# A change to a kernel

A Trainium2 kernel in raw Bass. Each change is traced through the code before it is run; then its result is given, and at the end why.

## The inputs

From the reference program:

~~~python
kernel_name = 'mk_metaformer_d2_conv_nchw128_r4_430bcb'
~~~

The reference program's inputs, by name, type and shape:

~~~text
x: float32 [8, 32, 16, 16]
L0_conv_freq_weights: float32 [32]
L0_conv_wq: float32 [32, 32]
L0_conv_bq: float32 [32]
L0_conv_wk: float32 [32, 32]
L0_conv_bk: float32 [32]
L0_conv_wv: float32 [32, 32]
L0_conv_bv: float32 [32]
L0_conv_wo: float32 [32, 32]
L0_conv_bo: float32 [32]
L0_ffn_ffn_w1: float32 [33, 19, 32, 128]
L0_ffn_ffn_b1: float32 [33, 19, 128]
L0_ffn_ffn_w2: float32 [33, 19, 128, 32]
L0_ffn_ffn_b2: float32 [33, 19, 32]
L0_ffn_wq: float32 [33, 19, 32, 32]
L0_ffn_wk: float32 [33, 19, 32, 32]
L0_ffn_wv: float32 [33, 19, 32, 32]
L0_ffn_wo: float32 [33, 19, 32, 32]
L0_ffn_attn_mask: bool [33, 19]
L0_ffn_ffn_mask: bool [33, 19]
L1_conv_w_off: float32 [54, 32, 3, 3]
L1_conv_b_off: float32 [54]
L1_conv_w: float32 [32, 32, 3, 3]
L1_conv_b: float32 [32]
L1_conv_gamma: float32 [32]
L1_conv_beta: float32 [32]
L1_ffn_gate_w: float32 [16, 32]
L1_ffn_gate_b: float32 [16]
L1_ffn_weight1: float32 [16, 33, 128]
L1_ffn_weight2: float32 [16, 129, 32]
~~~

## The kernel

This version passes the check below. Parts that the changes do not touch are left out, as marked.

~~~python
import concourse.bass as bass
from concourse import mybir
from contextlib import ExitStack
import numpy as np
B, C, H, W = 8, 32, 16, 16
N = H * W
P = 128
BP = P // C
J = B // BP
F = J * N
NH = N // P
STEPS, OPS = 33, 19
HID = 128
DG, K = 2, 3
TAPS = K * K
CG = C // DG
GK = DG * TAPS
# ... lines 18 to 26 stand in the diff
WINBANK = (5, 1)
WROWS = 8
SROWS = 4
NSTART = H + 1
MID = (SROWS - 1) / 2
SBLK = 2 * W
KBG = TAPS * BP * DG
# ... lines 34 to 41 stand in the diff
XROWS = SROWS + H + 4
K3 = 3
f32 = mybir.dt.float32
i32 = mybir.dt.int32
u32 = mybir.dt.uint32
ALU = mybir.AluOpType
ACT = mybir.ActivationFunctionType
AX = mybir.AxisListType
def constants():
# ... lines 51 to 53 left out
    cols["center"] = np.eye(P) - cols["mean"]
# ... lines 55 to 78 left out
def step_codes():
    return np.broadcast_to(4 * np.arange(STEPS)[None, :] - NONE, (OPS, STEPS)).astype(np.float32)
class Chain:
    def __init__(self, eng, sem):
        self.eng, self.sem, self.n = eng, sem, 0
# ... lines 84 to 87 left out
def metaformer_kernel(nc, a, out):
# ... lines 89 to 91 left out
    def sb(name, shape, dt=f32):
        return ctx.enter_context(nc.sbuf_tensor(name, shape, dt))
    sems = {}
    def sem(name):
        if name not in sems:
            sems[name] = ctx.enter_context(nc.semaphore(name))
        return sems[name]
    with ctx:
        cst = sb("cst", [P, NCST])
        NFIRST = CA["eps"][1]
        def const(name):
            return cst[:, CA[name][0]:CA[name][1]]
        ident, meanm, center, fold, ones, repl = (
            const(n) for n in ("ident", "mean", "center", "fold", "ones", "repl"))
        zero = cst[:, CA["base"][1] - 1:CA["base"][1]]
# ... lines 107 to 112 stand in the diff
        a4s = sb("a4s", [P, 4, C])
        a4t = sb("a4t", [P, 4, P])
        r4 = sb("r4", [P, 4, P])
        acol = sb("acol", [P, 4])
        bvrow = sb("bvrow", [P, C])
        q_sb = sb("q_sb", [P, F])
        k_sb = sb("k_sb", [P, F])
        v_sb = sb("v_sb", [P, J * NH, P])
        negmax = sb("negmax", [P, B, NH])
        att = sb("att", [P, F])
        masks = sb("masks", [OPS, 2, STEPS], i32)
        codes = sb("codes", [OPS, STEPS])
        table = sb("table", [OPS, 2, STEPS + TPAD])
        nexts_op = sb("nexts_op", [OPS, STEPS + 1], i32)
        nexts = sb("nexts", [1, OPS * (STEPS + 1)], i32)
        top = sb("top", [1, 8])
        topi = sb("topi", [1, 8], u32)
        rs4 = sb("rs4", [P, 4, C])
        w1 = sb("w1", [P, 2, HID])
        w2b1 = sb("w2b1", [HID, 2, C + 1])
        b2 = sb("b2", [P, 2])
# ... lines 134 to 142 left out
        xwin = sb("xwin", [P, J, XROWS, W])
# ... lines 144 to 158 left out
        probs = smatT[:, :, :, :, :].rearrange("p r k g n -> p (r k g n)")[:, 0:4 * F].rearrange(
            "p (r h m) -> p r h m", r=4, h=NH)
        probsT = early[:, 0:B * F].rearrange("p (r h m) -> p r h m", r=B, h=NH)
        relu = smatT[:, :, :, :, :].rearrange("p r k g n -> p (r k g n)")[:, 0:BP * F].rearrange(
# ... lines 163 to 166 left out
        bn = sb("bn", [P, 9])
# ... lines 168 to 179 left out
        rest = sb("rest", [P, N])
        pm = sb("pm", [P, N])
        pmT = sb("pmT", [P, NH, P])
        ut = sb("ut", [P, J * NH, P])
        pooled = sb("pooled", [P, E, BP, J])
        stacked = sb("stacked", [P, E // BP, BP, B])
        hid = sb("hid", [HID, E * B])
        eo = sb("eo", [P, BP, C])
        eoT = sb("eoT", [P, C])
# ... lines 189 to 195 stand in the diff
        for n in ATT:
            sem("r_" + n)
        loop_sems = range(sem(LOOP[0]).num, sem("r_" + ATT[-1]).num + 1)
        assert len(loop_sems) == len(LOOP) + len(ATT)
        for n in ("l_pick", "go_pe", "go_act", "go_sp", "clear_pe", "clear_act"):
            sem(n)
        load_sems = []
        for p in range(2):
            first = sem("l_w1_%d" % p).num
            sem("l_w2_%d" % p)
            sem("l_b2_%d" % p)
            load_sems.append(range(first, sem("l_attn_w_%d" % p).num + 1))
            assert len(load_sems[p]) == 4
        block = ctx.enter_context(nc.Block())
        def dr(name):
            return a[name]
        def every_pair(ap):
            return ap.unsqueeze(0).broadcast_to([BP, *ap.shape])
# ... lines 214 to 216 left out
        def att_pe(pe, px, weights, u_half=None, clock=None):
            S = lambda n: sem(px + n)
            wq_, wk_, wv_, wo_ = weights
            def project(bank, w, j):
                nc.tensor.matmul(ps[:, bank, 0:N], w, u[:, j * N:(j + 1) * N], start=True, stop=True).then_inc(S("proj"), 1)
            def scores(ts):
                for h in range(NH):
                    for t in ts:
                        j, bp = t // BP, t % BP
                        rows, q0 = slice(C * bp, C * bp + C), j * N + h * P
# ... lines 227 to 270 left out
            else:
                for bank, w in ((0, wq_), (2, wk_)):
                    nc.tensor.matmul(ps[:, bank, :], w, u[:, :], start=True, stop=True).then_inc(S("proj"), 1)
# ... lines 274 to 311 left out
        def att_act(act, px, bk):
# ... lines 313 to 330 left out
            def reciprocals(j):
                half = slice(j * N, j * N + N)
                act.wait_ge(S("su"), j + 1)
                total = ps[:, 4, 0:N] if j and px == "a_" else ps[:, 2, half]
                nc.scalar.activation(rstd[:, half], total, ACT.Ln).then_inc(S("ln"), 1)
                act.wait_ge(S("ln"), j + 1)
                nc.scalar.activation(rstd[:, half], rstd[:, half], ACT.Exp, scale=-1.0).then_inc(S("re"), 1)
# ... lines 338 to 348 left out
        def table_step(link, t):
            am, fm_ = masks[:, 0, :], masks[:, 1, :]
            t0, t1 = table[:, 0, :], table[:, 1, :]
            if t == 0:
                link.eng.wait_ge(sem("ld_m"), 48)
                link(nc.vector.memset(table[:, :, STEPS:], 0.0))
                link(nc.vector.tensor_tensor(t1[:, 0:STEPS], am, fm_, ALU.max))
                link(nc.vector.scalar_tensor_tensor(out=t0[:, 0:STEPS], in0=am, scalar=2.0, in1=codes[:, :],
                                                    op0=ALU.mult, op1=ALU.add))
            elif t == 1:
                link(nc.vector.tensor_tensor(t0[:, 0:STEPS], t0[:, 0:STEPS], fm_, ALU.add))
                link(nc.vector.tensor_tensor(t0[:, 0:STEPS], t0[:, 0:STEPS], t1[:, 0:STEPS], ALU.mult))
            elif t < 5:
                for n in (2 * (t - 2), 2 * (t - 2) + 1):
                    d, (src_, dst) = 1 << n, ((t0, t1) if n % 2 == 0 else (t1, t0))
                    link(nc.vector.tensor_tensor(dst[:, 0:STEPS], src_[:, 0:STEPS], src_[:, d:d + STEPS], ALU.min))
            elif t == 5:
                nc.vector.tensor_scalar(nexts_op[:, :], t0[:, 0:STEPS + 1], float(NONE), None,
                                        ALU.add).then_inc(sem("table_op"), 1)
        def att_dve(dve, px, bq, bv, between=None):
            S = lambda n: sem(px + n)
            def queries(j, count):
                half = slice(j * N, j * N + N)
                dve.wait_ge(S("proj"), count)
                nc.vector.tensor_scalar(q_sb[:, half], ps[:, 0, 0:N] if halves else ps[:, 0, half], bq, QSCALE,
                                        ALU.add, ALU.mult).then_inc(S("q"), 1)
# ... lines 375 to 382 left out
            def attended(j):
                half = slice(j * N, j * N + N)
                dve.wait_ge(S("av"), j + 1)
                dve.wait_ge(S("re"), j + 1)
                nc.vector.tensor_tensor(att[:, half], ps[:, 3 if j else 7, 0:N], rstd[:, half],
                                        ALU.mult).then_inc(S("att"), 1)
            halves = px == "a_"
            queries(0, 1)
            if between:
                between()
# ... lines 393 to 400 left out
            else:
                nc.vector.tensor_tensor(v_sb[:, :, :].rearrange("p i (g c) -> p (i g) c", c=C),
                                        ps[:, 7, :].rearrange("p (i c) -> p i c", c=C),
                                        bv.unsqueeze(1).broadcast_to([P, J * NH * BP, C]),
                                        ALU.add).then_inc(S("v"), 1)
# ... lines 406 to 411 left out
            attended(0)
            attended(1)
        def keep_clock(n, bank, weights=meanm, data=cst[:, 0:N]):
            for _ in range(n):
                nc.tensor.matmul(ps[:, bank, 0:N], weights, data, start=True, stop=True)
        def keep_long(n, bank):
            for _ in range(n):
                nc.tensor.matmul(ps[:, bank, :], meanm, cst[:, 0:2 * N], start=True, stop=True)
# ... lines 420 to 431 stand in the diff
                nc.tensor.matmul(ps[:, VBANK[j], 0:N], meanm, sq[:, j * N:(j + 1) * N],
                                 start=True, stop=True).then_inc(sem("norm_var"), 1)
            keep_clock(fills, bank)
        def norm_act(act, i, eps, shift=0.0):
            for j in range(J):
                act.wait_ge(sem("norm_c"), J * (i - 1) + j + 1)
                nc.scalar.activation(sq[:, j * N:(j + 1) * N], ps[:, CBANK[j], 0:N], ACT.Square, bias=shift).then_inc(sem("norm_sq"), 1)
            for j in range(J):
                half = slice(j * N, j * N + N)
                act.wait_ge(sem("norm_var"), J * (i - 1) + j + 1)
                nc.scalar.activation(rstd[:, half], ps[:, VBANK[j], 0:N], ACT.Ln, bias=eps).then_inc(sem("norm_ln"), 1)
                act.wait_ge(sem("norm_ln"), J * (i - 1) + j + 1)
                nc.scalar.activation(rstd[:, half], rstd[:, half], ACT.Exp, scale=-0.5).then_inc(sem("norm_rstd"), 1)
        def norm_dve(dve, i, j):
            dve.wait_ge(sem("norm_rstd"), J * (i - 1) + j + 1)
            return ps[:, CBANK[j], 0:N], rstd[:, j * N:(j + 1) * N]
        def recurrent(eng, body):
            cur = eng.alloc_register("cur")
            op = eng.alloc_register("op")
# ... lines 451 to 460 stand in the diff
                eng.reg_add(at, at, cur)
                ati = eng.snap(at, min_val=0, max_val=OPS * (STEPS + 1) - 1)
                eng.load(code, nexts[0:1, bass.ds(ati, 1)])
                eng.reg_alu(cur, code, 2, ALU.logical_shift_right)
# ... lines 465 to 504 stand in the diff
                    sem("l_w1_%d" % p), 16)
# ... lines 506 to 522 stand in the diff
                pe.sem_clear(sem("clear_pe"))
            def attention(self, pe, wi, p):
# ... lines 525 to 532 stand in the diff
                for g in range(BP):
                    rows = slice(C * g, C * g + C)
                    nc.tensor.matmul(ps[:, g, :], w1[rows, p, :], u[rows, :],
                                     start=True, stop=True).then_inc(sem("l_hid"), 1)
                pe.wait_ge(sem("l_w2_%d" % p), 16)
                pe.wait_ge(sem("l_b2_%d" % p), 16)
                pe.wait_ge(sem("l_rc"), 1)
                nc.tensor.matmul(ps[0:1, 5, 0:C], rcol[:, :], w2, start=True, stop=False)
                nc.tensor.matmul(ps[0:1, 5, 0:C], b2[0:C, p:p + 1], ident[0:C, 0:C],
                                 start=False, stop=True).then_inc(sem("l_col"), 1)
                for g in range(BP):
                    pe.wait_ge(sem("l_relu_dve" if g % 2 else "l_relu_act"), g // 2 + 1)
                    last = nc.tensor.matmul(ps[C * g:C * g + C, 4, :], w2, relu[:, g, :],
# ... lines 546 to 570 stand in the diff
                for g in (0, 2):
                    act.wait_ge(sem("l_hid"), g + 1)
# ... lines 573 to 590 stand in the diff
                for g in range(BP):
                    rows = slice(C * g, C * g + C)
                    last = nc.vector.tensor_copy(r4[rows, :, rows], rs4[rows, :, :])
                last.then_inc(sem("r_w"), 1)
                att_dve(dve, "r_", zero, None)
# ... lines 596 to 602 stand in the diff
                    nc.vector.tensor_scalar(relu[:, g, :], ps[:, g, :], w2b1[:, p, C:C + 1], 0.0,
                                            ALU.add, ALU.max).then_inc(sem("l_relu_dve"), 1)
# ... lines 605 to 641 stand in the diff
            link(nc.vector.max_index(topi[:, :], top[:, :], ps[0:1, 5, 0:OPS]))
            dve.sem_inc(sem("go_sp"), 1)
            dve.sem_inc(sem("go_pe"), 1)
            dve.sem_inc(sem("go_act"), 1)
        def by_fit(eng, fit_run, wide_run):
            eng.wait_ge(sem("c_fit"), 1)
            fits = eng.alloc_register("fits")
            eng.load(fits, fiti[0:1, 0:1])
            with eng.If_cmp(fits, 0, "IS_NE"):
                fit_run(eng)
            with eng.If_cmp(fits, 0, "IS_EQ"):
# ... lines 653 to 687 left out
        def relu_later(act, jh):
            act.wait_ge(sem("p_ax"), jh)
            nc.scalar.activation(tx[:, jh, :, :], tx[:, jh, :, :], ACT.Relu, bias=1.0, scale=-1.0).then_inc(sem("p_tx"), 1)
        def sigmoid_mask(dve, link, jh):
            dve.wait_ge(sem("c_me"), jh + 1)
            m = msk[:, jh, :]
            link(nc.vector.tensor_scalar(m, m, 1.0, None, ALU.add))
            link(nc.vector.reciprocal(m, m))
        def row_weights(dve, jh):
# ... lines 697 to 700 left out
            nc.vector.scalar_tensor_tensor(out=ty[:, jh, :, :], in0=disty[:, jh, :, :], scalar=-1.0 if jh else 1.0,
                                           in1=msk[:, jh, :].unsqueeze(2).broadcast_to([P, KBG, SROWS]),
                                           op0=ALU.mult, op1=ALU.mult).then_inc(sem("s_ty"), 1)
        def tent_y(act):
# ... lines 705 to 708 left out
            nc.scalar.activation(d, d, ACT.Relu, bias=1.0, scale=-1.0).then_inc(sem("s_ay"), 1)
# ... lines 710 to 712 left out
        def relu_x(act):
            act.wait_ge(sem("s_ax"), 1)
            nc.scalar.activation(tx[:, 0, :, :], distx[:, :, :], ACT.Relu, bias=1.0, scale=-1.0).then_inc(sem("s_tx"), 1)
        def window_transposes(jh, bank, part=range(12)):
            j, t0 = jh // NH, -SROWS if jh % NH == 0 else 5
            for i in part:
                t = t0 + i
                n = 2 * SROWS if t + SROWS < NSTART else SROWS
                rows = xwin[:, j, SROWS + t:SROWS + t + n, :].rearrange("p r c -> p (r c)")
                last = nc.tensor.transpose(ps[0:n * W, bank + i // 4, (i % 4) * P:(i % 4 + 1) * P], rows, ident)
            return last
        def keep_windows(copy, jh, bank, done):
            got = ps[:, bank:bank + 3, :].rearrange("p b (s x) -> p (b s) x", x=P)
            for g in range(DG):
                rows, chans = slice(64 * g, 64 * g + 64), slice(CG * g, CG * g + CG)
# ... lines 728 to 736 left out
        def step_weights(n, part=slice(0, K3)):
            jh, ki = n // K, n % K
            count = part.stop - part.start
            us = slice(BP * DG * (K * ki + part.start), BP * DG * (K * ki + part.stop))
            shape = [P, count * BP * DG, SROWS, W]
            return nc.vector.tensor_tensor(
                smat[:, n % 3, BP * part.start:BP * part.stop, :].rearrange("p u (g r c) -> p (u g) r c", g=DG, c=W),
                ty[:, jh, us, :].unsqueeze(3).broadcast_to(shape), tx[:, jh, us, :].unsqueeze(2).broadcast_to(shape),
                ALU.mult)
# ... lines 746 to 765 left out
        def fit_act(act):
# ... lines 767 to 772 left out
            for n in range(NSTEP):
# ... lines 774 to 777 left out
                bank = 3 * (n % 2)
                nc.scalar.activation(smatT[:, n % 2, :, :, :].rearrange("p k g n -> p (k g n)"),
                                     ps[:, bank:bank + 3, :].rearrange("p b n -> p (b n)"),
# ... lines 781 to 790 left out
        def fit_pe(pe):
            def transposes(n):
                bank = 3 * (n % 2)
# ... lines 794 to 797 left out
                for u in range(K * BP):
                    if n == 0 and u % BP == 0:
                        pe.wait_ge(sem("f_w0"), u // BP + 1)
                    last = nc.tensor.transpose(ps[:, bank + u // BP, (u % BP) * P:(u % BP + 1) * P],
                                               smat[:, n % 3, u, :], ident)
                last.then_inc(sem("f_tr"), 1)
            def products(n):
# ... lines 805 to 809 left out
                for blk in range(P // SBLK):
                    cols = slice(blk * SBLK, (blk + 1) * SBLK)
# ... lines 812 to 826 left out
            keep_clock(2, 0)
# ... lines 828 to 837 left out
        def wide_dve(dve):
# ... lines 839 to 845 left out
            for jh in range(J * NH):
                o = om[:, jh, 0, :].rearrange("p (k b g) -> p k b g", b=BP, g=DG)
                link(nc.vector.tensor_tensor(
                    o, o, const("widen").rearrange("p (k g) -> p k g", g=DG).unsqueeze(2).broadcast_to([P, TAPS, BP, DG]),
                    ALU.add))
# ... lines 851 to 855 left out
            for n, (jh, ki, g, w_) in enumerate(WIDE):
                if n % WJH == 0:
                    if jh:
                        sigmoid_mask(dve, link, jh)
                    for w in range(2):
# ... lines 861 to 866 left out
                        link(nc.vector.tensor_tensor(tyw[:, w, jh, :, :], distw[:, w, :, :],
                                                     msk[:, jh, :].unsqueeze(2).broadcast_to(shape), ALU.mult))
# ... lines 869 to 872 left out
                us = slice(K * BP * ki, K * BP * (ki + 1))
# ... lines 874 to 876 left out
                nc.vector.tensor_tensor(smat[:, n % 3, :, :].rearrange("p u (r c) -> p u r c", c=W),
                                        rows.unsqueeze(3).broadcast_to(shape), colw.unsqueeze(2).broadcast_to(shape),
                                        ALU.mult).then_inc(sem("w_w"), 1)
# ... lines 880 to 882 left out
        def wide_act(act):
# ... lines 884 to 893 left out
            for n, (jh, ki, g, w_) in enumerate(WIDE):
                if n % WJH == 0:
                    for w in range(2):
# ... lines 897 to 900 left out
                        nc.scalar.activation(d, d, ACT.Relu, bias=1.0, scale=-1.0).then_inc(sem("w_ay"), 1)
# ... lines 902 to 907 left out
        def wide_pe(pe):
            pe.wait_ge(sem("f_xta"), DG * (J * NH - 1))
            for j in range(J):
                for w in range(2):
                    last = nc.tensor.transpose(
                        ps[:, 2 + j, w * P:(w + 1) * P],
                        xwin[:, j, XTOP + WROWS * w:XTOP + WROWS * w + WROWS, :].rearrange("p r c -> p (r c)"), ident)
# ... lines 915 to 949 left out
        def _(sp):
            for j in range(J):
                sp.dma_start(x[:, j * N:(j + 1) * N], dr("x")[:, j * N:(j + 1) * N]).then_inc(sem("ld_x%d" % j), 16)
            sp.dma_start(a4[:, :, :], every_pair(dr("L0_conv_w4"))).then_inc(sem("ld_a"), 16)
            sp.dma_start(acol[:, :], every_pair(dr("L0_conv_col"))).then_inc(sem("ld_a"), 16)
            sp.dma_start(bvrow[:, :], dr("L0_conv_bv").partition_broadcast(P)).then_inc(sem("ld_a"), 16)
            sp.dma_start(masks[:, 0, :], dr("L0_ffn_attn_mask")).then_inc(sem("ld_m"), 16)
            sp.dma_start(masks[:, 1, :], dr("L0_ffn_ffn_mask")).then_inc(sem("ld_m"), 16)
            sp.dma_start(codes[:, :], dr("codes")).then_inc(sem("ld_m"), 16)
            sp.wait_ge(sem("table_op"), 1)
            sp.dma_start(nexts[0:1, :].rearrange("a (o s) -> a o s", o=OPS), nexts_op[:, :]).then_inc(sem("table"), 16)
            sp.wait_ge(sem("table"), 16)
            recurrent(sp, SPBody())
            for j in range(J):
                half = slice(j * N, j * N + N)
                sp.wait_ge(sem("out_ready"), j + 1)
                sp.dma_start(out[:, half], fin[:, half]).then_inc(sem("stored"), 16)
            sp.wait_ge(sem("stored"), 16 * J)
        @block.gpsimd
        def _(pool):
# ... lines 970 to 974 left out
            pool.dma_start(woff_n[:, :], dr("L1_conv_w_off").rearrange("o c a b -> o (c a b)")).then_inc(sem("ld_c"), 16)
            pool.dma_start(wc_n[:, :], dr("L1_conv_w").rearrange("o c a b -> o (c a b)")).then_inc(sem("ld_c"), 16)
            pool.dma_start(gw_n[:, :], dr("L1_ffn_gate_w")).then_inc(sem("ld_c"), 16)
            pool.dma_start(boff[:, :], dr("L1_conv_b_off").partition_broadcast(P)).then_inc(sem("ld_c"), 16)
            pool.dma_start(ccol[:, :], every_pair(dr("L1_conv_col"))).then_inc(sem("ld_d"), 16)
            pool.dma_start(gb[:, :], dr("L1_ffn_gate_b").rearrange("(e k) -> e k", k=1).unsqueeze(1).broadcast_to(
                [E, B, 1])).then_inc(sem("ld_d"), 16)
            w1_ = dr("L1_ffn_weight1").rearrange("(q g) d h -> g d q h", g=BP)
            for g in range(BP):
                pool.dma_start(ew1[C * g:C * g + C, :, :], w1_[g, 0:C, :, :]).then_inc(sem("ld_d"), 16)
            pool.dma_start(eb1[:, :], dr("L1_ffn_weight1")[:, C, :]).then_inc(sem("ld_d"), 16)
            w2_ = dr("L1_ffn_weight2").rearrange("e h o -> h e o")
            pool.dma_start(ew2[:, :, :], w2_[0:HID, :, :]).then_inc(sem("ld_d"), 16)
            pool.dma_start(eb2[:, :], dr("L1_ffn_weight2")[:, HID, :]).then_inc(sem("ld_d"), 16)
            pool.wait_ge(sem("b_u"), 3)
            nc.gpsimd.memset(xwin[:, :, 0:XTOP, :], 0.0).then_inc(sem("zero_x"), 1)
            nc.gpsimd.memset(xwin[:, :, XTOP + H:, :], 0.0).then_inc(sem("zero_x"), 1)
            nc.gpsimd.memset(xt[:, :, :, :, :], 0.0).then_inc(sem("zero_x"), 1)
            for g in range(DG):
                other = slice(CG * (1 - g), CG * (1 - g) + CG)
                nc.gpsimd.memset(xtw[:, :, g, :, :, other], 0.0).then_inc(sem("zero_x"), 1)
            tents_pool(pool)
        @block.scalar
        def _(act):
            act.dma_start(cst[:, 0:NFIRST], dr("cst")[:, 0:NFIRST]).then_inc(sem("ld_norm"), 16)
            act.dma_start(cst[:, NFIRST:], dr("cst")[:, NFIRST:]).then_inc(sem("ld_cst"), 16)
# ... lines 1001 to 1008 left out
            for g in range(BP):
                rows = slice(C * g, C * g + C)
# ... lines 1011 to 1020 left out
            def exp_mask(jh):
                act.wait_ge(sem("c_oms"), jh + 1)
                nc.scalar.activation(msk[:, jh, :], om[:, jh, 2, :], ACT.Exp, scale=-1.0).then_inc(sem("c_me"), 1)
# ... lines 1024 to 1040 left out
            link(nc.scalar.activation(bn[:, 2:3], ps[:, 1, 0:1], ACT.Ln, bias=eps5))
            nc.scalar.activation(bn[:, 3:4], bn[:, 2:3], ACT.Exp, scale=-0.5).then_inc(sem("c_rs"), 1)
            act.wait_ge(sem("c_stat"), 4)
            norm_act(act, 4, eps5, bn[:, 8:9])
# ... lines 1045 to 1052 left out
        def _(pe):
            pe.wait_ge(sem("warm"), 1)
            keep_clock(3, 5, sq[:, 0:P], sq[:, 0:N])
            pe.wait_ge(sem("ld_norm"), 16)
            norm_pe(pe, 1, lambda j: (sem("ld_x%d" % j), 16), 2)
# ... lines 1058 to 1062 left out
                    nc.tensor.transpose(ps[0:C, 2, tap * OCH:(tap + 1) * OCH].rearrange("c (t k g) -> c t g k", t=3, g=DG),
                                        woff_n[:, tap::TAPS], ident[0:OCH, 0:OCH])
                for tap in range(TAPS):
                    nc.tensor.transpose(ps[0:C, 3, tap * C:(tap + 1) * C], wc_n[:, tap::TAPS], ident[0:C, 0:C])
                nc.tensor.transpose(ps[0:C, 4, 0:E], gw_n[:, :], ident[0:E, 0:E]).then_inc(sem("c_w"), 1)
            att_pe(pe, "a_", [a4t[:, n, :] for n in range(4)], "a_u", keep_clock)
            norm_pe(pe, 2, lambda j: (sem("a_x"), j + 1), 2)
            pe.wait_ge(sem("b_u"), 1)
            nc.tensor.matmul(ps[0:1, 5, 0:C], u[0:C, 0:1], ident[0:C, 0:C], start=True, stop=True).then_inc(sem("b_col"), 1)
# ... lines 1072 to 1080 stand in the diff
                ki, kj = tap // K, tap % K
                to, frm, n = max(0, 1 - kj), max(0, kj - 1), W - abs(kj - 1)
                for bp in range(BP):
                    rows = slice(C * bp, C * bp + C)
                    for j in range(J):
                        o = ps[OPAD * j:OPAD * j + OPAD, bp, 0:N].rearrange("o (r c) -> o r c", c=W)
                        last = nc.tensor.matmul(o[:, :, to:to + n], woff[rows, tap, :],
                                                xwin[rows, j, XTOP - 1 + ki:XTOP - 1 + ki + H, frm:frm + n],
# ... lines 1089 to 1106 left out
            keep_clock(2, 4)
            pe.wait_ge(sem("f_xtd"), DG)
            window_transposes(3, WINBANK[1]).then_inc(sem("c_xt"), 1)
            keep_clock(4, 4)
            def to_end():
                keep_clock(4, 4)
# ... lines 1113 to 1115 left out
                nc.tensor.matmul(ps[:, 1, 0:1], fold, bn[:, 1:2], start=True, stop=True).then_inc(sem("c_fold"), 1)
                keep_clock(5, 4)
                def shift():
                    pe.wait_ge(sem("c_stat"), 3)
                    nc.tensor.matmul(ps[:, 5, 0:1], center, bn[:, 7:8], start=True, stop=True).then_inc(sem("c_fold"), 1)
                norm_pe(pe, 4, lambda j: (sem("c_xn"), j + 1), 2, 4, shift)
# ... lines 1122 to 1138 left out
                keep_clock(2, 4)
# ... lines 1140 to 1143 left out
                keep_clock(1, 4)
# ... lines 1145 to 1151 left out
                keep_clock(1, 1)
# ... lines 1153 to 1167 left out
                keep_clock(1, 1)
# ... lines 1169 to 1180 left out
        def _(dve):
            nc.vector.memset(sq[:, 0:N], 0.0).then_inc(sem("warm"), 1)
            link = Chain(dve, sem("d_main"))
            def weights_of_1():
# ... lines 1185 to 1188 left out
                for g in range(BP):
                    rows = slice(C * g, C * g + C)
# ... lines 1191 to 1193 left out
            for j in range(J):
                centered, scale = norm_dve(dve, 1, j)
                nc.vector.scalar_tensor_tensor(out=u[:, j * N:(j + 1) * N], in0=centered, scalar=acol[:, 0:1], in1=scale,
                                               op0=ALU.mult, op1=ALU.mult).then_inc(sem("a_u"), 1)
# ... lines 1198 to 1202 left out
            for j in range(J):
                half = slice(j * N, j * N + N)
                dve.wait_ge(sem("a_wo"), j + 1)
                nc.vector.scalar_tensor_tensor(out=x[:, half], in0=ps[:, j, 0:N], scalar=acol[:, 3:4], in1=x[:, half],
                                               op0=ALU.add, op1=ALU.add).then_inc(sem("a_x"), 1)
            centered, scale = norm_dve(dve, 2, 0)
            for cols in (FIRST, REST):
                nc.vector.tensor_tensor(u[:, cols], centered[:, cols], scale[:, cols], ALU.mult).then_inc(sem("b_u"), 1)
            dve.wait_ge(sem("b_col"), 1)
# ... lines 1212 to 1219 stand in the diff
                for j in range(J):
                    last = nc.vector.tensor_copy(gwt[C * g:C * g + C, j, :, g, j], ps[0:C, 4, 0:E])
            last.then_inc(sem("c_wd"), 1)
            nc.vector.tensor_copy(ebcol[:, :].rearrange("p (e b) -> p e b", b=B),
# ... lines 1224 to 1230 stand in the diff
            for bp in (1, 3):
                dve.wait_ge(sem("c_omc"), bp + 1)
                nc.vector.tensor_copy(omc[:, bp, :], ps[:, bp, 0:N]).then_inc(sem("c_omd"), 1)
            def offsets(jh):
                j, h = jh // NH, jh % NH
                dve.wait_ge(sem("c_om"), h + 1)
                got = ps[:, OMBANK[h], :].rearrange("p (b j o) -> p b j o", b=BP, j=J)[:, :, j, :]
                nc.vector.tensor_tensor(om[:, jh, :, :].rearrange("p t (k b g) -> p b (t k) g", b=BP, g=DG),
                                        got[:, :, 0:OCH].rearrange("p b (x g) -> p b x g", g=DG),
                                        offb[:, :].rearrange("p (x g) -> p x g", g=DG).unsqueeze(1).broadcast_to(
                                            [P, BP, OCH // DG, DG]),
                                        ALU.add).then_inc(sem("c_oms"), 1)
# ... lines 1243 to 1257 left out
            first_weights(slice(0, 1))
# ... lines 1259 to 1261 left out
            first_weights(slice(1, 2))
            first_weights(slice(2, K3))
# ... lines 1264 to 1266 left out
            link(nc.vector.bn_stats(stats[:, :], ps[:, 7, :]))
            nc.vector.bn_aggr(agg[:, :], stats[:, :]).then_inc(sem("c_stat"), 1)
            dve.wait_ge(sem("c_fold"), 1)
            link(nc.vector.tensor_tensor(bn[:, 0:1], agg[:, 0:1], ps[:, 0, 0:1], ALU.subtract))
            nc.vector.scalar_tensor_tensor(out=bn[:, 1:2], in0=bn[:, 0:1], scalar=bn[:, 0:1], in1=agg[:, 1:2],
                                           op0=ALU.mult, op1=ALU.add).then_inc(sem("c_stat"), 1)
            link(nc.vector.tensor_tensor(bn[:, 5:6], ps[:, 0, 0:1], ccol[:, 0:1], ALU.add))
            link(nc.vector.tensor_tensor(bn[:, 6:7], ccol[:, 0:1], bn[:, 5:6], ALU.subtract))
            dve.wait_ge(sem("c_rs"), 1)
# ... lines 1276 to 1282 stand in the diff
                                           op0=ALU.mult, op1=ALU.add).then_inc(sem("c_stat"), 1)
            scaled(1)
            dve.wait_ge(sem("c_fold"), 3)
            nc.vector.tensor_copy(bn[:, 8:9], ps[:, 5, 0:1]).then_inc(sem("c_stat"), 1)
            dve.wait_ge(sem("c_stat"), 4)
            for j in range(J):
                centered, scale = norm_dve(dve, 4, j)
                nc.vector.scalar_tensor_tensor(out=u[:, j * N:(j + 1) * N], in0=centered, scalar=bn[:, 8:9], in1=scale,
                                               op0=ALU.add, op1=ALU.mult).then_inc(sem("e_u"), 1)
            dve.wait_ge(sem("e_lg"), 1)
            link(nc.vector.max(ltop[:, :], ps[:, 0, 0:N]))
            link(nc.vector.tensor_scalar(lnm[:, 0:1], ltop[:, 0:1], gb[:, 0:1], -1.0, ALU.add, ALU.mult))
            nc.vector.tensor_tensor(lnm[:, 1:2], lnm[:, 0:1], gb[:, 0:1], ALU.add).then_inc(sem("e_max"), 1)
# ... lines 1296 to 1299 left out
            nc.vector.scalar_tensor_tensor(out=pm[:, :], in0=pr[:, :], scalar=lnm[:, 3:4], in1=mask[:, :],
                                           op0=ALU.mult, op1=ALU.mult).then_inc(sem("e_pm"), 1)
# ... lines 1302 to 1305 left out
            for j in range(J):
                last = nc.vector.tensor_tensor(pooled[:, :, :, j], both[:, j, :, :, j],
                                               const("ownc").unsqueeze(1).broadcast_to([P, E, BP]), ALU.mult)
            last.then_inc(sem("e_in"), 1)
            dve.wait_ge(sem("e_sel"), 3)
            nc.vector.tensor_tensor(stacked[:, :, :, :].rearrange("p q g b -> p q g b"),
                                    ps[:, 5, 0:E * B].rearrange("p (q g b) -> p q g b", g=BP, b=B),
                                    const("ownc").unsqueeze(1).unsqueeze(3).broadcast_to([P, E // BP, BP, B]),
                                    ALU.mult).then_inc(sem("e_in"), 1)
            dve.wait_ge(sem("e_mlp"), 2)
            link(nc.vector.tensor_tensor(eo[:, :, :], ps[:, 7, 0:BP * C].rearrange("p (g o) -> p g o", g=BP),
                                         const("owne").unsqueeze(2).broadcast_to([P, BP, C]), ALU.mult))
            link(nc.vector.tensor_reduce(eoT[:, :], eo[:, :, :].rearrange("p g o -> p o g"), AX.X, ALU.add))
            for j in range(J):
                nc.vector.tensor_tensor(eol[:, j, :, :], eoT[:, :].unsqueeze(1).broadcast_to([P, BP, C]),
                                        const("own")[:, j * BP:(j + 1) * BP].unsqueeze(2).broadcast_to([P, BP, C]),
                                        ALU.mult).then_inc(sem("e_ol"), 1)
            for j in range(J):
                half = slice(j * N, j * N + N)
                dve.wait_ge(sem("e_y"), j + 1)
                nc.vector.scalar_tensor_tensor(out=fin[:, half], in0=ps[:, 2 + j, 0:N], scalar=bn[:, 7:8], in1=x[:, half],
                                               op0=ALU.add, op1=ALU.add).then_inc(sem("out_ready"), 1)
def pair_major(v):
    return np.asarray(v).reshape(BP, J, C, N).transpose(0, 2, 1, 3).reshape(P, F)
def kernel(**inputs):
# ... lines 1331 to 1341 left out
    inputs["L0_ffn_w4"] = np.concatenate([inputs.pop("L0_ffn_" + n) for n in ("wq", "wk", "wv", "wo")], -1)
    b1 = np.asarray(inputs.pop("L0_ffn_ffn_b1"))
    inputs["L0_ffn_ffn_w2b1"] = np.concatenate([inputs.pop("L0_ffn_ffn_w2"), b1[..., None]], -1)
    for name, v in inputs.items():
# ... lines 1346 to 1348 left out
        elif name in ("L0_ffn_w4", "L0_ffn_ffn_w1", "L0_ffn_ffn_w2b1", "L0_ffn_ffn_b2"):
# ... lines 1350 to 1352 left out
    out = nc.dram_tensor("out", (P, F), f32, kind="ExternalOutput").ap()
    metaformer_kernel(nc, aps, out)
    res = _run(nc, [arrays], core_ids=[0]).results[0]["out"]
    return np.ascontiguousarray(res.reshape(BP, C, J, H, W).transpose(0, 2, 1, 3, 4)).reshape(B, C, H, W)
~~~

## The check

Each version is built for the chip and then run in the instruction-level simulator with its race detector on. The run must end, and the outputs must be finite and agree with the reference within bounds. A version can fail by a data race, a semaphore race, a deadlock, NaN or inf, wrong values, a read of memory that it has not written, or a refusal by the build. The simulator fills memory that was never written with NaN and refuses most reads of bytes that still belong to an earlier tile.

## Change 1, to the kernel above

~~~diff
--- before.py
+++ after.py
@@ -18,9 +18,9 @@
 OCH = 3 * GK
 E, TOPK = 16, 8
 QSCALE = float(C) ** -0.5
-NEST = (3, 3, 2)
-assert 2 * NEST[0] * NEST[1] * NEST[2] >= STEPS
-NONE = 4 * STEPS
+ROUNDS = (STEPS + 1) // 2
+NONE = 256
+assert NONE >= 4 * STEPS
 TPAD = 32
 TAKEN = -3e38
 OMBANK = (4, 0)
@@ -34,8 +34,7 @@
 ACT_COPIES = (1, 2, 6)
 CBANK, VBANK = (6, 7), (0, 1)
 FIRST, REST = slice(0, 1), slice(1, N)
-FILL = (0, 1)
-LONG = 3
+LONG = 1
 OPAD = 64
 CENTER = TAPS // 2
 XTOP = SROWS + 2
@@ -107,6 +106,7 @@
         eps6, eps5 = cst[:, CA["eps"][0]:CA["eps"][0] + 1], cst[:, CA["eps"][0] + 1:CA["eps"][1]]
         x = sb("x", [P, F])
         u = sb("u", [P, F])
+        xs = sb("xs", [P, F])
         sq = sb("sq", [P, F])
         rstd = sb("rstd", [P, F])
         a4 = sb("a4", [P, 4, C])
@@ -189,7 +189,7 @@
         eol = sb("eol", [P, J, BP, C])
         fin = sb("fin", [P, F])
         ps = ctx.enter_context(nc.psum_tensor("ps", [P, 8, 512], f32))
-        LOOP = ["l_col", "l_done", "l_hc", "l_rc", "l_hid", "l_relu_act", "l_relu_dve", "l_ffn", "l_h"]
+        LOOP = ["l_col", "l_done", "l_hc", "l_rc", "l_hid", "l_relu_act", "l_relu_dve", "l_ffn", "l_h", "l_xs"]
         ATT = ["w", "proj", "q", "k", "v", "sc", "mx", "ex", "pt", "pta", "ptd", "su", "ln", "re", "av", "att", "wo", "fin"]
         for n in LOOP:
             sem(n)
@@ -420,12 +420,12 @@
         def keep_warm(n, bank):
             for _ in range(n):
                 nc.tensor.matmul(ps[0:C, bank, 0:2 * C], meanm[:, 0:C], cst[:, 0:2 * C], start=True, stop=True)
-        def norm_pe(pe, i, ready, fills, bank=5, between=None):
+        def norm_pe(pe, i, ready, fills, bank=5, between=None, src=x):
             for j in range(J):
                 if j and between:
                     between()
                 pe.wait_ge(*ready(j))
-                nc.tensor.matmul(ps[:, CBANK[j], 0:N], center, x[:, j * N:(j + 1) * N],
+                nc.tensor.matmul(ps[:, CBANK[j], 0:N], center, src[:, j * N:(j + 1) * N],
                                  start=True, stop=True).then_inc(sem("norm_c"), 1)
             for j in range(J):
                 pe.wait_ge(sem("norm_sq"), J * (i - 1) + j + 1)
@@ -451,10 +451,10 @@
             code = eng.alloc_register("code")
             at = eng.alloc_register("at")
             wi = eng.alloc_register("wi")
-            live = eng.alloc_register("live")
+            stride = eng.alloc_register("stride")
             has_att = eng.alloc_register("has_att")
             has_ffn = eng.alloc_register("has_ffn")
-            def fetch():
+            def fetch(p):
                 body.start(eng)
                 eng.load(op, topi[0:1, 0:1])
                 eng.reg_mul(at, op, STEPS + 1)
@@ -465,40 +465,35 @@
                 if body.loads:
                     eng.reg_mul(wi, cur, OPS)
                     eng.reg_add(wi, wi, op)
+                    eng.reg_alu(wi, wi, STEPS * OPS - 1, ALU.min)
+                    body.load(eng, wi, p)
+                    with eng.If_cmp(code, NONE, "IS_GE"):
+                        body.finish(eng, p)
                 eng.reg_add(cur, cur, 1)
             eng.reg_mov(cur, 0)
-            eng.reg_mov(live, 1)
-            fetch()
-            with eng.Fori(0, NEST[0]), eng.If_cmp(live, 1, "IS_EQ"), \
-                    eng.Fori(0, NEST[1]), eng.If_cmp(live, 1, "IS_EQ"), eng.Fori(0, NEST[2]):
+            eng.reg_mov(stride, 1)
+            fetch(0)
+            with eng.Fori(0, ROUNDS, stride):
                 for p in range(2):
-                    with eng.If_cmp(live, 1, "IS_EQ"):
-                        with eng.If_cmp(code, NONE, "IS_LT"):
-                            body.begin(eng)
-                            eng.reg_alu(has_ffn, code, 1, ALU.bitwise_and)
-                            eng.reg_alu(has_att, code, 2, ALU.bitwise_and)
-                            with eng.If_cmp(has_att, 0, "IS_NE"):
-                                body.attention(eng, wi, p)
-                            with eng.If_cmp(has_ffn, 0, "IS_NE"):
-                                body.ffn(eng, wi, p, fetch)
-                            with eng.If_cmp(has_ffn, 0, "IS_EQ"):
-                                body.no_ffn(eng, p, fetch)
-                        with eng.If_cmp(code, NONE, "IS_GE"):
-                            body.finish(eng)
-                            eng.reg_mov(live, 0)
+                    with eng.If_cmp(code, NONE, "IS_LT"):
+                        body.begin(eng, p)
+                        eng.reg_alu(has_ffn, code, 1, ALU.bitwise_and)
+                        eng.reg_alu(has_att, code, 2, ALU.bitwise_and)
+                        with eng.If_cmp(has_att, 0, "IS_NE"):
+                            body.attention(eng, wi, p)
+                        with eng.If_cmp(has_ffn, 0, "IS_NE"):
+                            body.ffn(eng, p, fetch)
+                        with eng.If_cmp(has_ffn, 0, "IS_EQ"):
+                            body.no_ffn(eng, p, fetch)
+                eng.reg_alu(stride, code, 8, ALU.logical_shift_right)
+                eng.reg_mul(stride, stride, ROUNDS)
+                eng.reg_add(stride, stride, 1)
         class SPBody:
             loads = True
             def start(self, sp):
                 sp.wait_ge(sem("go_sp"), 1)
                 sp.sem_clear(sem("go_sp"))
-            def begin(self, sp):
-                pass
-            def attention(self, sp, wi, p):
-                i = sp.snap(wi, min_val=0, max_val=STEPS * OPS - 1)
-                w4 = dr("L0_ffn_w4")[bass.ds(i, 1), :, :].rearrange("o c d -> (o c) d")
-                sp.dma_start(rs4[:, :, :].rearrange("p a c -> p (a c)"), every_pair(w4)).then_inc(
-                    sem("l_attn_w_%d" % p), 16)
-            def ffn(self, sp, wi, p, fetch):
+            def load(self, sp, wi, p):
                 i = sp.snap(wi, min_val=0, max_val=STEPS * OPS - 1)
                 step = lambda name: dr("L0_ffn_ffn_" + name)[bass.ds(i, 1)]
                 sp.dma_start(w1[:, p, :], every_pair(step("w1").rearrange("o c d -> (o c) d"))).then_inc(
@@ -506,17 +501,26 @@
                 sp.dma_start(w2b1[:, p, :], step("w2b1").rearrange("o c d -> (o c) d")).then_inc(sem("l_w2_%d" % p), 16)
                 sp.dma_start(b2[:, p:p + 1], every_pair(step("b2").rearrange("o (c k) -> (o c) k", k=1))).then_inc(
                     sem("l_b2_%d" % p), 16)
-                fetch()
+            def finish(self, sp, p):
+                for name in ("w1", "w2", "b2"):
+                    sp.wait_ge(sem("l_%s_%d" % (name, p)), 16)
+            def begin(self, sp, p):
+                pass
+            def attention(self, sp, wi, p):
+                i = sp.snap(wi, min_val=0, max_val=STEPS * OPS - 1)
+                w4 = dr("L0_ffn_w4")[bass.ds(i, 1), :, :].rearrange("o c d -> (o c) d")
+                sp.dma_start(rs4[:, :, :].rearrange("p a c -> p (a c)"), every_pair(w4)).then_inc(
+                    sem("l_attn_w_%d" % p), 16)
+            def ffn(self, sp, p, fetch):
+                fetch(1 - p)
             def no_ffn(self, sp, p, fetch):
-                fetch()
-            def finish(self, sp):
-                pass
+                fetch(1 - p)
         class PEBody:
             loads = False
             def start(self, pe):
                 pe.wait_ge(sem("go_pe"), 1)
                 pe.sem_clear(sem("go_pe"))
-            def begin(self, pe):
+            def begin(self, pe, p):
                 pe.wait_ge(sem("c_wa"), 2 * BP)
                 pe.wait_ge(sem("c_wd"), 1)
                 pe.wait_ge(sem("clear_pe"), 1)
@@ -525,8 +529,7 @@
                 pe.wait_ge(sem("r_w"), 1)
                 att_pe(pe, "r_", [r4[:, n, :] for n in range(4)])
                 pe.wait_ge(sem("r_fin"), 1)
-            def ffn(self, pe, wi, p, fetch):
-                keep_clock(FILL[p], 7)
+            def ffn(self, pe, p, fetch):
                 w2 = w2b1[:, p, 0:C]
                 pe.wait_ge(sem("l_w1_%d" % p), 16)
                 nc.tensor.matmul(ps[:, 6, 0:1], w1[0:C, p, :], u[0:C, 0:1], start=True, stop=True).then_inc(sem("l_hc"), 1)
@@ -546,25 +549,22 @@
                                             start=True, stop=True)
                 last.then_inc(sem("l_ffn"), 1)
                 keep_long(LONG, 7)
-                fetch()
+                fetch(1 - p)
             def no_ffn(self, pe, p, fetch):
                 nc.tensor.matmul(ps[0:1, 5, 0:C], u[0:C, 0:1], ident[0:C, 0:C],
                                  start=True, stop=True).then_inc(sem("l_col"), 1)
-                fetch()
-            def finish(self, pe):
-                norm_pe(pe, 3, lambda j: (sem("b_x"), j + 1), 0)
-                keep_long(LONG + 1, 5)
+                fetch(1 - p)
         class ACTBody:
             loads = False
             def start(self, act):
                 act.wait_ge(sem("go_act"), 1)
                 act.sem_clear(sem("go_act"))
-            def begin(self, act):
+            def begin(self, act, p):
                 act.wait_ge(sem("clear_act"), 1)
                 act.sem_clear(sem("clear_act"))
             def attention(self, act, wi, p):
                 att_act(act, "r_", 0.0)
-            def ffn(self, act, wi, p, fetch):
+            def ffn(self, act, p, fetch):
                 act.wait_ge(sem("l_w2_%d" % p), 16)
                 act.wait_ge(sem("l_hc"), 1)
                 nc.scalar.activation(rcol[:, :], ps[:, 6, 0:1], ACT.Relu, bias=w2b1[:, p, C:C + 1]).then_inc(sem("l_rc"), 1)
@@ -573,18 +573,20 @@
                     nc.scalar.activation(relu[:, g, :], ps[:, g, :], ACT.Relu,
                                          bias=w2b1[:, p, C:C + 1]).then_inc(sem("l_relu_act"), 1)
                 act.sem_inc(sem("l_done"), 1)
-                fetch()
+                fetch(1 - p)
             def no_ffn(self, act, p, fetch):
                 act.sem_inc(sem("l_done"), 1)
-                fetch()
-            def finish(self, act):
-                pass
+                fetch(1 - p)
         class DVEBody:
             loads = False
             def start(self, dve):
                 pass
-            def begin(self, dve):
-                pass
+            def begin(self, dve, p):
+                dve.wait_ge(sem("l_xs"), J)
+                dve.sem_clear(loop_sems)
+                dve.sem_clear(load_sems[1 - p])
+                dve.sem_inc(sem("clear_pe"), 1)
+                dve.sem_inc(sem("clear_act"), 1)
             def attention(self, dve, wi, p):
                 dve.wait_ge(sem("l_attn_w_%d" % p), 16)
                 dve.wait_ge(sem("zero_r4"), 1)
@@ -596,7 +598,7 @@
                 dve.wait_ge(sem("r_wo"), J)
                 nc.vector.tensor_copy(u[:, :].rearrange("p (j n) -> p j n", j=J), ps[:, 0:J, 0:N]).then_inc(sem("r_fin"), 1)
                 dve.wait_ge(sem("r_fin"), 1)
-            def ffn(self, dve, wi, p, fetch):
+            def ffn(self, dve, p, fetch):
                 dve.wait_ge(sem("l_w2_%d" % p), 16)
                 def hidden(g):
                     dve.wait_ge(sem("l_hid"), g + 1)
@@ -605,37 +607,31 @@
                 hidden(1)
                 self.pick(dve)
                 hidden(3)
-                fetch()
+                fetch(1 - p)
                 dve.wait_ge(sem("l_b2_%d" % p), 16)
                 dve.wait_ge(sem("l_ffn"), 1)
+                for j in range(J):
+                    half = slice(j * N, j * N + N)
+                    nc.vector.scalar_tensor_tensor(out=xs[:, half], in0=ps[:, 4, half], scalar=b2[:, p:p + 1],
+                                                   in1=x[:, half], op0=ALU.add, op1=ALU.add).then_inc(sem("l_xs"), 1)
                 nc.vector.tensor_scalar(u[:, :], ps[:, 4, :], b2[:, p:p + 1], None, ALU.add).then_inc(sem("l_h"), 1)
                 dve.wait_ge(sem("l_h"), 1)
-                self.end(dve, p)
+                dve.wait_ge(sem("l_done"), 1)
             def no_ffn(self, dve, p, fetch):
                 self.pick(dve)
-                fetch()
-                self.end(dve, p)
+                fetch(1 - p)
+                summed()
+                for name in ("w1", "w2", "b2"):
+                    dve.wait_ge(sem("l_%s_%d" % (name, p)), 16)
+                dve.wait_ge(sem("l_done"), 1)
             def pick(self, dve):
                 dve.wait_ge(sem("l_col"), 1)
                 pick_op(dve, "l_pick")
                 dve.sem_clear(sem("l_pick"))
-            def end(self, dve, p):
-                dve.wait_ge(sem("l_done"), 1)
-                dve.sem_clear(loop_sems)
-                dve.sem_clear(load_sems[p])
-                dve.sem_inc(sem("clear_pe"), 1)
-                dve.sem_inc(sem("clear_act"), 1)
-            def finish(self, dve):
-                for j in range(J):
-                    half = slice(j * N, j * N + N)
-                    nc.vector.tensor_tensor(x[:, half], x[:, half], u[:, half], ALU.add).then_inc(sem("b_x"), 1)
-                dve.wait_ge(sem("zero_x"), 5)
-                for j in range(J):
-                    centered, scale = norm_dve(dve, 3, j)
-                    nc.vector.scalar_tensor_tensor(out=xwin[:, j, XTOP:XTOP + H, :],
-                                                   in0=centered.rearrange("p (r c) -> p r c", r=H), scalar=0.0,
-                                                   in1=scale.rearrange("p (r c) -> p r c", r=H),
-                                                   op0=ALU.max, op1=ALU.mult).then_inc(sem("c_u"), 1)
+        def summed():
+            for j in range(J):
+                half = slice(j * N, j * N + N)
+                nc.vector.tensor_tensor(xs[:, half], x[:, half], u[:, half], ALU.add).then_inc(sem("l_xs"), 1)
         def pick_op(dve, name):
             link = Chain(dve, sem(name))
             link(nc.vector.max(top[:, :], ps[0:1, 5, 0:OPS]))
@@ -1072,9 +1068,11 @@
             weights_of_3()
             pe.wait_ge(sem("b_u"), 3)
             pe.wait_ge(sem("table"), 16)
-            keep_warm(18, 7)
-            keep_long(LONG, 7)
+            keep_warm(14, 7)
+            keep_long(3, 7)
             recurrent(pe, PEBody())
+            norm_pe(pe, 3, lambda j: (sem("l_xs"), j + 1), 0, src=xs)
+            keep_long(2, 5)
             pe.wait_ge(sem("c_wd"), 1)
             pe.wait_ge(sem("c_u"), J)
             for tap in (CENTER, *range(CENTER), *range(CENTER + 1, TAPS)):
@@ -1212,8 +1210,6 @@
             pick_op(dve, "d_pick")
             centered, scale = norm_dve(dve, 2, 1)
             nc.vector.tensor_tensor(u[:, N:], centered, scale, ALU.mult).then_inc(sem("b_u"), 1)
-            dve.sem_inc(sem("clear_pe"), 1)
-            dve.sem_inc(sem("clear_act"), 1)
             dve.wait_ge(sem("zero_c"), 3)
             dve.wait_ge(sem("c_w"), 1)
             for g in range(BP):
@@ -1224,7 +1220,16 @@
                                   ident[0:E, 0:E].unsqueeze(2).broadcast_to([E, E, B])).then_inc(sem("c_wd"), 1)
             dve.wait_ge(sem("ld_c"), 64)
             dve.wait_ge(sem("table"), 16)
+            dve.wait_ge(sem("b_u"), 3)
+            summed()
             recurrent(dve, DVEBody())
+            dve.wait_ge(sem("zero_x"), 5)
+            for j in range(J):
+                centered, scale = norm_dve(dve, 3, j)
+                nc.vector.scalar_tensor_tensor(out=xwin[:, j, XTOP:XTOP + H, :],
+                                               in0=centered.rearrange("p (r c) -> p r c", r=H), scalar=0.0,
+                                               in1=scale.rearrange("p (r c) -> p r c", r=H),
+                                               op0=ALU.max, op1=ALU.mult).then_inc(sem("c_u"), 1)
             link(nc.vector.tensor_tensor(offb[:, :].rearrange("p (t k g) -> p t k g", t=3, g=DG),
                                          boff[:, :].rearrange("p (t g k) -> p t k g", t=3, g=DG),
                                          const("base").rearrange("p (t k g) -> p t k g", t=3, g=DG), ALU.add))
@@ -1276,7 +1281,7 @@
             link(nc.vector.tensor_tensor(bn[:, 4:5], bn[:, 3:4], ccol[:, 1:2], ALU.mult))
             def scaled(j):
                 half = slice(j * N, j * N + N)
-                nc.vector.scalar_tensor_tensor(out=x[:, half], in0=ps[:, 7, half], scalar=bn[:, 4:5], in1=x[:, half],
+                nc.vector.scalar_tensor_tensor(out=x[:, half], in0=ps[:, 7, half], scalar=bn[:, 4:5], in1=xs[:, half],
                                                op0=ALU.mult, op1=ALU.add).then_inc(sem("c_xn"), 1)
             scaled(0)
             nc.vector.scalar_tensor_tensor(out=bn[:, 7:8], in0=bn[:, 6:7], scalar=bn[:, 4:5], in1=ccol[:, 2:3],
~~~

### Trace

1. The hunks, in order.
   - Constants: `NEST` becomes `ROUNDS = 17`, `NONE` goes from 132 to 256, `FILL` goes, and `LONG` becomes 1.
   - New SBUF tensor `xs` [128, 512] fp32, 2 KiB per partition. `LOOP` gains `l_xs`.
   - `norm_pe` gains `src`.
   - `recurrent`: `live` becomes `stride`, `fetch(p)` calls `load` and `finish` on SP, and one `Fori` replaces the nest.
   - SP: w1, w2b1 and b2 are loaded inside the fetch for slot `p`, whether the step has an ffn or not. `rs4` stays in `attention`.
   - PE and ACT: signatures change, and norm 3 moves after the loop.
   - DVE: the clears move from `end` to `begin`. `xs` is written in `ffn` or by `summed`, and a new `l_xs` wait appears.
   - Warm-up counts change; the initial `clear_*` increments go; the xwin block moves after the loop; `scaled` reads `xs`.

2. Codes. `step_codes` gives 4s-256. The table forms (4s-256+2am+fm) times max(am, fm), which is 0 where neither is set. The padding is 0. The minimum over shifts 1 to 32 picks the first live s, and the largest slice is 32:65, equal to STEPS+TPAD = 65. Adding 256 gives at most 4*32+3 = 131 for a live step and 256 for none. `IS_LT 256` separates them.

3. Loop. ROUNDS = 17 gives 34 slots for at most 33 steps. Trip 0 with a live code: `stride` = 0*17+1 = 1. At the end code = 256: 256>>8 = 1, `stride` = 18, so any counter from 0 to 16 passes 17. If code reaches 256 after slot 0, slot 1 is skipped by `IS_LT`. The last legal fetch has cur = 33, at most 18*34+33 = 645, which is the snap bound. No fetch follows code 256, so cur = 65 is never used. All engines compute the same values.

4. `wi` at the end: cur = 64 gives 64*19+op, up to 1234. `reg_alu(wi, wi, STEPS * OPS - 1, ALU.min)` brings it to 626, inside the snap range. Whether the builder takes `min` and a register stride is not shown; nothing printed forbids either.

5. Does the early load overwrite a slot still in use? Take step k in slot 0. SP loads slot 1 after `go_sp`, which DVE raises in `pick` of step k. Slot 1 was last read in step k-1. There PE's reads precede `l_ffn`, which DVE waits for; ACT's relu reads precede `l_relu_act`, which PE waits for before `l_ffn`; the u write is followed by a wait on `l_h`; the new xs reads of `b2` are covered by `dve.wait_ge(sem("l_xs"), J)` in step k's `begin`. The old bytes are free.

6. Load semaphores. `begin(p)` clears `load_sems[1 - p]`. The next increments of that slot come from DMAs issued after `go_sp` of the same step, which is later on DVE. Slot 0's first loads, perhaps in flight, are not touched by `begin(0)`, which clears slot 1 at zero. `begin(1)` clears slot 0 after step 0. With ffn, DVE waited for w2 and b2, and w1 is ordered through PE's wait and `l_ffn`. Without ffn, DVE waits for all three at 16. ACT's wait on w2 lies before `l_done`, which DVE waits for. The Trainium skill's DMA page says only the full 16 means landed, and each wait uses 16.

7. The last load has no consumer. SP `finish(p)` waits 16 on the three semaphores of the slot just loaded. They were cleared before `go_sp`, so no stale 16 passes, and DVE runs no further `begin` that would clear them. The DMAs are drained.

8. `rs4` and `l_attn_w_p`: SP issues after the fetch. DVE's copies from `rs4` lead to `r_w`, to PE, to `l_col`, to DVE, to `go_sp`. The increment lands in slot p, while `begin(p)` clears only 1-p. Closed. `topi` is likewise safe: the next pick needs w2 or attn_w at 16, and SP issues those after reading `topi`.

9. Loop semaphores. Before the loop DVE waits `b_u` 3 and `summed()` raises `l_xs` to 2. `begin` waits 2, clears, then raises `clear_pe` and `clear_act`. PE and ACT wait on these before any loop increment. In a middle step `l_xs` again gets exactly 2, from the two ffn instructions or from `summed`. `l_h` and `l_done` are both waited before the clear. PE's loop waits precede `l_ffn` or `l_col`. The range assertion holds: `l_xs` is the tenth LOOP name and is numbered before the `r_` group.

10. Could PE's norm 3 pass on an old `l_xs`? After a last step, PE had passed `clear_pe`, which DVE raised after clearing `l_xs`. So 1 and 2 come only from that step's writes. With no live step they come from the first `summed()`. In both cases nothing clears them afterwards.

11. PSUM overlap: norm 3 on PE can start at `l_xs` = 1 while DVE still reads bank 4 for the second half and for u. PE writes banks 6 and 7, later 0 and 1, then `keep_long(2, 5)` in bank 5. Bank 4 is not written until after `c_u`. Bank 6's ACT read ended at `l_rc`; banks 0 to 3 ended at the relu semaphores; bank 5 was read before `go_pe`. No shared bank remains.

12. Data through `xs`. Its operands in `ffn` are one PSUM fp32, one SBUF tensor and a [P,1] scalar, legal on VectorE. Value: ps+b2+x, the same as x+u. `x` stays unsummed, and `scaled` computes from `xs` into `x`, so norm 4 and `fin` see the sum. DVE reads `xs` long after `norm_rstd`, which follows PE's waits on both `l_xs` values. The first `summed` reads `x` after norm 2 of both halves, which depends on `a_x`, and reads `u` after `b_u` 3. Successive xs writes are separated by `begin`'s wait.

13. `b_x` loses its producer and its printed waiter together; omitted lines cannot show another. Next step's PE read of `u` follows `l_h` through `clear_pe`. `finish` is called only for SP, whose `loads` is true, and `summed` is in scope when called.

14. Growth of 2 KiB has no formable total. Riskiest is the early load of slot 1-p against the late read of `b2`; the wait on `l_h` and `begin`'s wait on `l_xs` close it. No printed line leads to a failure; the forecast is a pass, with residual doubt on builder support for `min` and the register stride.

Verdict before the run: it passes the check (chance of passing: 84 in 100).

### Result

The version passed the check. It also gave the right result on a Trainium2 chip.

## Why change 1 passed

A near version failed with a semaphore race:

~~~text
SemaphoreRace: The program ends on core 0 but no engine of the core is ordered after these semaphore increments. Wait for each on core 0 before the program ends (a plain Pool drain also waits for Pool's own DMAs):
  semaphore $134 l_w1_0: SP (I-236) (incremented it to 16)
  semaphore $136 l_b2_0: SP (I-246) (incremented it to 16)
~~~

From that version to this one:

~~~diff
--- before.py
+++ after.py
@@ -468,4 +468,6 @@
                     eng.reg_alu(wi, wi, STEPS * OPS - 1, ALU.min)
                     body.load(eng, wi, p)
+                    with eng.If_cmp(code, NONE, "IS_GE"):
+                        body.finish(eng, p)
                 eng.reg_add(cur, cur, 1)
             eng.reg_mov(cur, 0)
@@ -500,4 +502,7 @@
                 sp.dma_start(b2[:, p:p + 1], every_pair(step("b2").rearrange("o (c k) -> (o c) k", k=1))).then_inc(
                     sem("l_b2_%d" % p), 16)
+            def finish(self, sp, p):
+                for name in ("w1", "w2", "b2"):
+                    sp.wait_ge(sem("l_%s_%d" % (name, p)), 16)
             def begin(self, sp, p):
                 pass
~~~

The likeliest break was the last prefetch. `body.load(eng, wi, p)` runs in every fetch, including the one that returns `NONE`. All engines then skip the body through `IS_LT`, so no PE, ACT or DVE wait consumes those three DMAs.

The closing lines are `with eng.If_cmp(code, NONE, "IS_GE"):` and `body.finish(eng, p)`, which waits 16 on `l_w1`, `l_w2` and `l_b2` of the slot just loaded. DVE's `begin` cleared that slot before raising `go_sp`, so an old 16 cannot satisfy them, and no later `begin` clears them.

The near version lacks exactly these lines. Its message names SP's increments of `l_w1_0` and `l_b2_0` to 16 with no engine ordered after them at the end. That fits a final load into slot 0. Why `l_w2_0` is not listed is not shown.

The rule, that some engine of the core must be ordered after a DMA's semaphore increment before the program ends, comes from the message. The DMA page adds that only the full 16 means the data has landed.

For live steps, the early load is safe because the previous user of the slot is finished before `go_sp`; `dve.wait_ge(sem("l_xs"), J)` covers the `b2` reads of the two `xs` writes, and the wait on `l_h` covers that of the `u` write.

The trace in hindsight. Step 7 decided the case: it saw that "The last load has no consumer" and closed it with the three waits in SP's `finish`, including why a stale 16 cannot pass. Step 14 nevertheless ranked the `b2` overwrite as riskiest; the near run shows that the unconsumed load was a real break point. Recounted: 18*34+33 = 645, 64*19+18 = 1234 clamped to 626, stride 17+1 = 18, largest live code 131, `l_xs` tenth in `LOOP`. The pass settles step 4's doubt whether the builder takes `ALU.min` and a register stride, and step 14's space total that could not be formed.

To carry over. When a loop starts to prefetch for a step that may not run, follow the last prefetch: some engine must be ordered after its full semaphore count before the program ends; here SP waits for it, on semaphores cleared before that load was issued.
